# A change to a kernel

A Trainium2 kernel in raw Bass. Each change is traced through the code before it is run; then its result is given, and at the end why.

## The inputs

The reference program's inputs, by name, type and shape:

~~~text
x: float32 [8, 1024, 512]
condB_zX: float32 [8]
condB_zY: float32 [8]
condB_zR: float32 [8]
itok_B_0_2: int32 [8]
itok_B_0_7: int32 [8]
itok_B_0_6: int32 [8]
L1_cond_W1: float32 [512, 128]
L1_cond_b1: float32 [128]
L1_cond_v: float32 [128]
L2_cond_weight: float32 [8, 512, 512]
L2_cond_bias: float32 [8, 512]
L3_cond_down_w: float32 [8, 512, 128]
L3_cond_down_b: float32 [8, 128]
L3_cond_up_w: float32 [8, 128, 512]
L3_cond_up_b: float32 [8, 512]
L3_cond_ln_g: float32 [8, 512]
L3_cond_ln_b: float32 [8, 512]
~~~

## The kernel

This version passes the check below. Parts that the changes do not touch are left out, as marked.

~~~python
from contextlib import ExitStack
import numpy as np
import concourse.bass as bass
from concourse import mybir
F32 = mybir.dt.float32
F32R = mybir.dt.float32r
I32 = mybir.dt.int32
ALU = mybir.AluOpType
ACT = mybir.ActivationFunctionType
AX = mybir.AxisListType
P = 128
BIG = -1.0e30
EPS = 1e-5
TABLE = 7
Z_X, Z_Y, CENTRE, MINUS_R, IS_PREFIX, IS_POSTFIX, IS_CLOZE = range(7)
def wait_past(eng, sem, count):
    if isinstance(count, int) and count <= 0:
        return
    eng.wait_ge(sem, count)
class Chain:
    def __init__(self, sem, per_batch):
        self.sem, self.per_batch, self.n, self.base = sem, per_batch, 0, 0
    def start(self, batch):
        self.n, self.base = 0, batch * self.per_batch
    def mark(self, ins):
        ins.then_inc(self.sem, 1)
        self.n += 1
        return self.n
    def wait(self, eng, n=None):
        eng.wait_ge(self.sem, self.base + (self.n if n is None else n))
    def end(self):
        assert self.n == self.per_batch, (self.n, self.per_batch)
def build(nc, x, condB_zX, condB_zY, condB_zR, itok_B_0_2, itok_B_0_7, itok_B_0_6,
          L1_W1, L1_b1, L1_v, L2_w, L2_b, L3_dw, L3_db, L3_uw, L3_ub, L3_g, L3_b, out):
    B, S, D = x.shape
    A = L1_W1.shape[1]
    NJ = S // P
    KD = D // P
    NC = NJ // 2
    NSUB, NPROF = L2_w.shape[0], L3_dw.shape[0]
    assert A == P and NJ == 8 and KD == 4
    HALF = S // 2
    NB = NJ * NJ
    MASK = P + NB + NJ
    YB, XB, TB, OB = 3, 3, 2, 4
    with ExitStack() as ctx:
        def sb(name, shape, dt=F32):
            return ctx.enter_context(nc.sbuf_tensor(name, shape, dt))
        def ps(name, cols):
            return ctx.enter_context(nc.psum_tensor(name, [P, cols], F32))
        def sem(name):
            return ctx.enter_context(nc.semaphore(name))
# ... lines 53 to 55 left out
        bias_rows_on = sb("bias_rows_on", [P, P], F32R)
        ones = sb("ones", [P, P])
        v_rep = sb("v_rep", [P, P])
        v_col = sb("v_col", [P, 1])
        b1_col = sb("b1_col", [P, 1])
        w1 = sb("w1", [P, KD, A])
        minus_half = sb("minus_half", [P, 1])
        raw3 = sb("raw3", [P, 3, B])
        iota_i = sb("iota_i", [P, NJ], I32)
        tok_i = sb("tok_i", [P, B], I32)
        tok_f = sb("tok_f", [P, B])
        table = sb("table", [P, TABLE, B])
        xn = sb("xn", [P, 2, 2, D + 2])
# ... lines 69 to 79 left out
        x2f = sb("x2f", [P, 2, S])
        x1t, x2h, x2l = [], [], []
        for q in range(2):
            with nc.sbuf_tensor(f"x1t{q}", [P, KD, S], F32) as a:
# ... lines 84 to 92 left out
        wu = sb("wu", [P, D])
        wuh = sb("wuh", [P, D], F32R)
        wul = sb("wul", [P, D], F32R)
# ... lines 96 to 100 left out
        g_in = sb("g_in", [P, D])
        g_row = sb("g_row", [P, D])
        zf = x2f[:, 0, :]
        zh = sb("zh", [P, S], F32R)
        zl = sb("zl", [P, S], F32R)
        x3 = sb("x3", [P, XB, D])
        o_sb = sb("o_sb", [P, OB, D])
        stats = sb("stats", [P, TB, 6])
        mv = sb("mv", [P, TB, 2])
        ve = sb("ve", [P, TB])
        rstd = sb("rstd", [P, TB])
        carrier = sb("carrier", [P, 1])
        ys = [ps(f"y{i}", D) for i in range(YB)]
        NF = 5
        front_ps = ctx.enter_context(nc.psum_tensor("front_ps", [P, NF, 512], F32))
        pair_a = front_ps[:, 0:2, :].rearrange("p b n -> p (b n)")
        pair_b = front_ps[:, 2:4, :].rearrange("p b n -> p (b n)")
        cbank = front_ps[:, 4, :]
        SN, ZG = cbank[:, 0:NJ], cbank[:, NJ:2 * NJ]
        BZ = pair_a[:, 512:513]
        GROUPS = ((0, 3), (3, 6), (6, 8))
        GROUP_BANK = ((0, 1, 2), (3, 4, 2))
        NG = len(GROUPS)
        off = [0]
        def cols(n):
            off[0] += n
            return small[:, off[0] - n:off[0]]
        MI = cols(NJ)
        MDIAG, MCAR, M, NEGM = cols(NJ), cols(NJ), cols(NJ), cols(NJ)
        KM = cols(NB)
        ARG = cols(2 * NJ + NB)
        EX = cols(2 * NJ + NB)
        E_ROW, KAP, ALH = EX[:, 0:NJ], EX[:, NJ:NJ + NB], EX[:, NJ + NB:]
        ZD, CC, ZT, RZ, AL = cols(NJ), cols((KD + 1) * NJ), cols(NJ), cols(NJ), cols(NJ)
# ... lines 135 to 141 left out
        up_loaded = sem("up_loaded")
# ... lines 143 to 167 left out
        x2s = sem("x2s")
        x2h_ready = sem("x2h_ready")
        x2l_ready = sem("x2l_ready")
# ... lines 171 to 179 left out
        wuh_ready = sem("wuh_ready")
        wul_ready = sem("wul_ready")
# ... lines 182 to 184 left out
        g_ready = sem("g_ready")
        z_ps = sem("z_ps")
        zf_ready = sem("zf_ready")
        zl_ready = sem("zl_ready")
        y_ps = sem("y_ps")
        x3_ready = sem("x3_ready")
        u_ps = sem("u_ps")
        y_free = sem("y_free")
        ve_ready = sem("ve_ready")
        rstd_ready = sem("rstd_ready")
        fin_done = sem("fin_done")
        dve_front = sem("dve_front")
        dve_back = sem("dve_back")
        dve_setup = sem("dve_setup")
        pool_own = sem("pool_own")
        x_loaded = [sem("x_loaded0"), sem("x_loaded1")]
        stored = [sem(f"stored{i}") for i in range(OB)]
        CREDIT = NJ
        CONST_DMAS, CONST_MADE = 7, 4
        X_DMAS = [6] + [3] * (NC - 2) + [6]
        def x_count(n, c):
            return n * 16 * sum(X_DMAS[c % 2::2]) + 16 * sum(X_DMAS[c % 2:c + 1:2])
        def before(t, ring):
            return t - ring if t >= ring else max(u for u in range(NJ) if u % ring == t % ring) - NJ
        def half(h):
            return slice(h * HALF, (h + 1) * HALF)
        def blk(j):
            return slice(j * P, (j + 1) * P)
        DIFFUSE_AT = ((0, 1), (2,), (3,), (), (), (), (), ())
        def run(eng, program):
            program(None, 0, 0)
            with eng.Fori(0, B - 2, 2) as i:
                program(i, i + 1, 1)
                program(i + 1, i + 2, 0)
            program(B - 2, B - 1, 1)
            program(B - 1, None, 0)
        block = ctx.enter_context(nc.Block())
        @block.sync
        def _(sp):
            def col(a):
                return a.rearrange("(p o) -> p o", o=1)
            def spread(a):
                return a.rearrange("(o b) -> o b", o=1).to_broadcast([P, B])
            def load_constants():
                sp.dma_start(w1[:, :, :], L1_W1.rearrange("(k p) a -> p k a", p=P)).then_inc(const_in, 16)
                sp.dma_start(b1_col[:, :], col(L1_b1)).then_inc(const_in, 16)
                sp.dma_start(v_col[:, :], col(L1_v)).then_inc(const_in, 16)
                for q, z in enumerate((condB_zX, condB_zY, condB_zR)):
                    sp.dma_start(raw3[:, q, :], spread(z)).then_inc(const_in, 16)
                sp.dma_start(tok_i[:, :], spread(itok_B_0_2)).then_inc(const_in, 16)
# ... lines 235 to 237 left out
                def get(dst, lo, hi):
                    src = x[bass.ds(n, 1), lo:hi, :]
                    if hi - lo == size:
                        src = src.rearrange("b (j p) d -> p (b j) d", p=P)
                    else:
                        src = src.rearrange("b p d -> p (b d)")
                    sp.dma_start(dst, src).then_inc(x_loaded[sl], 16)
# ... lines 245 to 260 left out
            def token(tok, n, count):
                return sp.value_load(tok.rearrange("(o b) -> o b", o=1)[:, bass.ds(n, 1)],
                                     min_val=0, max_val=count - 1)
            def load_weights(n):
# ... lines 265 to 278 left out
                for q, (a, i) in enumerate(((L2_b, subject), (L3_b, profile), (L3_ub, profile))):
                    sp.dma_start(rows[:, q, :], a[bass.ds(i, 1), :].to_broadcast([P, D])
                                 ).then_inc(row_loaded, 16)
                wait_past(sp, wul_ready, n)
                wait_past(sp, g_ready, n)
                sp.dma_start(wu[:, :], L3_uw[bass.ds(profile, 1), :, :].rearrange("s p h -> p (s h)")
                             ).then_inc(up_loaded, 16)
                sp.dma_start(g_in[:, :], L3_g[bass.ds(profile, 1), :].to_broadcast([P, D])
                             ).then_inc(up_loaded, 16)
            def front(n):
                load_x(n, 0)
                load_x(n, 1)
                load_weights(n)
                load_x(n, 2)
                load_x(n, 3)
# ... lines 294 to 298 left out
        def _(pool):
            own = [0]
            def link(ins):
                own[0] += 1
                ins.then_inc(pool_own, 1)
                pool.wait_ge(pool_own, own[0])
            def constants():
                link(pool.memset(ident[:, :], 0.0))
                pool.affine_select(out=ident[:, :], in_=ident[:, :], compare_op=ALU.not_equal, fill=1.0,
                                   base=0, pattern=[[-1, P]], channel_multiplier=1).then_inc(const_made, 1)
                link(pool.memset(masks[:, :, :], 0.0))
                for kind, (op, sign) in enumerate(((ALU.is_ge, 1), (ALU.is_ge, -1), (ALU.not_equal, 1))):
                    own_block = masks[:, kind, 0:P]
                    link(pool.affine_select(out=own_block, in_=own_block, compare_op=op, fill=BIG,
                                            base=0, pattern=[[-sign, P]], channel_multiplier=sign))
                for kind, (op, sign) in enumerate(((ALU.is_gt, 1), (ALU.is_gt, -1), (ALU.not_equal, 1))):
                    pairs = masks[:, kind, P:P + NB].rearrange("p (a b) -> p a b", b=NJ)
                    link(pool.affine_select(out=pairs, in_=pairs, compare_op=op, fill=BIG, base=0,
                                            pattern=[[sign, NJ], [-sign, NJ]], channel_multiplier=0))
                count = [masks[:, kind, P + NB:MASK] for kind in range(3)]
                link(pool.iota(iota_i[:, :], pattern=[[P, NJ]], base=1, channel_multiplier=1))
                link(pool.tensor_copy(count[0], iota_i[:, :]))
                link(pool.tensor_scalar(count[1], count[0], -1.0, float(S + 1), ALU.mult, ALU.add))
                pool.memset(count[2], float(S - 1)).then_inc(const_made, 1)
                link(pool.memset(ones[:, :], 1.0))
                link(pool.memset(minus_half[:, :], -0.5))
                link(pool.memset(bias_rows_f[:, :], 0.0))
                link(pool.memset(bias_rows_f[0:1, :], 1.0))
                link(pool.memset(bias_rows_f[64:65, :], 1.0))
                pool.wait_ge(const_in, 16 * CONST_DMAS)
                pool.tensor_scalar(v_rep[:, :], ones[:, :], v_col[:, 0:1], 0.0, ALU.mult,
                                   ALU.add).then_inc(const_made, 2)
            def neighbours(n, c):
                sl = c % 2
                pool.wait_ge(x_loaded[sl], x_count(n, c))
                pool.tensor_tensor(xu[:, sl, :, :], xu[:, sl, :, :], xd[:, sl, :, :],
                                   ALU.add).then_inc(pool_b, 1)
                pool.wait_ge(halo, NC * n + c + 1)
                pool.wait_ge(pool_b, NC * n + c + 1)
                pool.tensor_tensor(xd[:, sl, :, :], xn[:, sl, :, 0:D], xn[:, sl, :, 2:D + 2],
                                   ALU.add).then_inc(pool_a, 1)
            def sum_rows(n):
                pool.wait_ge(row_loaded, 48 * n + 48)
                pool.tensor_tensor(rows[:, 0, :], rows[:, 0, :], rows[:, 1, :],
                                   ALU.add).then_inc(row_sum_ready, 1)
                pool.tensor_tensor(rows[:, 2, :], rows[:, 2, :], rows[:, 1, :],
                                   ALU.subtract).then_inc(row_sum_ready, 1)
            def bias_rest(n):
                wait_past(pool, rstd_ready, NJ * n)
                pool.wait_ge(row_sum_ready, 2 * n + 2)
                pool.wait_ge(bias_h, n + 1)
                rest = bias[64:P, :, :]
                pool.tensor_tensor(rest, rows[64:P, 0:3:2, :], rest.bitcast(F32),
                                   ALU.subtract).then_inc(bias_ready, 1)
                pool.wait_ge(bias_ready, n + 1)
            def root(b, t):
                r = t % TB
                pool.wait_ge(ve_ready, NJ * b + t + 1)
                pool.tensor_tensor(rstd[:, r:r + 1], ve[:, r:r + 1], minus_half[:, :],
                                   ALU.pow).then_inc(rstd_ready, 1)
            def program(b, n, q):
                for t in range(NJ):
                    if n is not None:
                        for c in DIFFUSE_AT[t]:
                            neighbours(n, c)
                    if n is not None and t == 3:
                        sum_rows(n)
                    if b is not None and t >= 1:
                        root(b, t - 1)
                if b is not None:
                    root(b, NJ - 1)
                if n is not None:
                    bias_rest(n)
            constants()
            run(pool, program)
        @block.tensor
        def _(pe):
            mm = pe.matmul
            def split_product(dst, parts, first, last):
                for q, (lhs, rhs) in enumerate(parts):
                    ins = mm(dst, lhs, rhs, start=first and q == 0, stop=last and q == len(parts) - 1,
                             skip_group_check=True)
                return ins
            def transpose_x1(n, c):
                pe.wait_ge(l0_done, NC * n + c + 1)
                wait_past(pe, *((wtl_ready, 2 * n), (wtl_ready, 2 * n), (x1t_ready, NC * n + 1),
                                (x1t_ready, NC * n + 2))[c])
                pair = (pair_a, pair_b)[c % 2]
                for k in range(KD):
                    for j in range(2):
                        ins = pe.transpose(pair[:, k * 2 * P + j * P:k * 2 * P + (j + 1) * P],
                                           x1[:, 2 * c + j, blk(k)], ident[:, :])
                ins.then_inc(xt_ps, 1)
            def score_hidden(n, q):
                pe.wait_ge(x1t_ready, NC * n + NC)
                for h in range(2):
                    for k in range(KD):
                        ins = mm(pair_a[:, half(h)], w1[:, k, :], x1t[q][:, k, half(h)],
                                 start=k == 0, stop=k == KD - 1)
                    ins.then_inc(h_ps, 1)
            def scores(n):
                for h in range(2):
                    pe.wait_ge(th_ready, 2 * n + h + 1)
                    mm(pair_b[:, half(h)], v_rep[:, :], th[:, half(h)], start=True, stop=True
                       ).then_inc(sc_ps, 1)
                wait_past(pe, x2s, KD * NG * n)
                for j in range(NJ):
                    ins = mm(SN[:, j:j + 1], th[:, blk(j)], v_col[:, :], start=True, stop=True)
                ins.then_inc(sn_ps, 1)
            def down_through_w(n):
                pe.wait_ge(wn_ready, n + 1)
                pe.wait_ge(th_ready, 2 * n + 2)
                for hb in range(KD):
                    for ob in range(KD):
                        ins = mm(pair_a[:, blk(hb)], wn[:, ob, blk(hb)], wd[:, ob, :],
                                 start=ob == 0, stop=ob == KD - 1)
                ins.then_inc(v_ps, 1)
                for ob in range(KD):
                    ins = mm(BZ, wd[:, ob, :], b_col[:, ob:ob + 1], start=ob == 0, stop=ob == KD - 1)
                ins.then_inc(bz_ps, 1)
            def block_sums(n):
                pe.wait_ge(ex_ready, n + 1)
                mm(ZG, ones[:, :], E_ROW, start=True, stop=True).then_inc(g_ps, 1)
            def transpose_w(n, q):
                pe.wait_ge(*((x2s, KD * NG * (n + 1)), (zf_ready, 4 * n + 4))[q])
                pair = (pair_b, pair_a)[q]
                for hb in (2 * q, 2 * q + 1):
                    for ob in range(KD):
                        o = (hb % 2) * D + ob * P
                        ins = pe.transpose(pair[:, o:o + P], wn[:, ob, blk(hb)], ident[:, :])
                ins.then_inc(wt_ps, 1)
            def transpose_p(n):
                pe.wait_ge(pn_ready, n + 1)
                pe.wait_ge(vl_ready, n + 1)
                pe.wait_ge(bz_ready, n + 1)
                for j in range(NJ):
                    ins = pe.transpose(pair_a[:, blk(j)], pn[:, blk(j)], ident[:, :])
                ins.then_inc(pt_ps, 1)
            def transpose_alpha(n):
                pe.wait_ge(al_ready, n + 1)
                pe.wait_ge(sb_read, n + 1)
                for j in range(NJ):
                    ins = pe.transpose(pair_b[:, blk(j)], AL[:, j:j + 1].to_broadcast([P, P]), ident[:, :])
                ins.then_inc(al_ps, 1)
            def pool_own_block(n, k):
                for g, (j0, j1) in enumerate(GROUPS):
                    last = [u for u in range(NG * k + g)
                            if GROUP_BANK[u // NG % 2][u % NG] == GROUP_BANK[k % 2][g]]
                    if last:
                        pe.wait_ge(x2s, KD * NG * n + last[-1] + 1)
                    else:
                        pe.wait_ge(*((pt_ready, n + 1) if k == 0 and g < 2 else (alb_ready, n + 1)))
                    for j in range(j0, j1):
                        o = (j - j0) * (P + 1)
# ... lines 453 to 455 left out
            def adapter_down(n, q):
                pe.wait_ge(x2s, KD * NG * n + 2 * NG + 2)
                pe.wait_ge(vl_ready, n + 1)
                for h in range(2):
                    for k in range(KD):
                        if h == 0:
                            pe.wait_ge(x2l_ready, KD * n + k + 1)
                        ins = split_product(pair_a[:, half(h)], (
                            (vh[:, k, :], x2h[q][:, k, half(h)]), (vl[:, k, :], x2h[q][:, k, half(h)]),
                            (vh[:, k, :], x2l[q][:, k, half(h)])), k == 0, k == KD - 1)
                    ins.then_inc(z_ps, 1)
# ... lines 467 to 479 left out
            def adapter_up(b, t):
                y = ys[t % YB]
                pe.wait_ge(x3_ready, NJ * b + t + 1)
                if t == 0:
                    pe.wait_ge(wul_ready, b + 1)
                if t % (NJ // 2) == 0:
                    pe.wait_ge(zl_ready, 2 * b + t // (NJ // 2) + 1)
                mm(y[:, :], bias_rows_on[:, :], bias[:, 1, :], start=False, stop=False, skip_group_check=True)
                ins = split_product(y[:, :], ((zh[:, blk(t)], wuh[:, :]), (zh[:, blk(t)], wul[:, :]),
                                              (zl[:, blk(t)], wuh[:, :])), False, True)
                ins.then_inc(u_ps, 1)
            def program(b, n, q):
                for t in range(NJ):
                    if b is not None:
                        linear(b, 1 - q, t)
                    if n is not None:
                        if t == 1:
                            transpose_x1(n, 0)
                            transpose_x1(n, 1)
                        if t == 2:
                            transpose_x1(n, 2)
                        if t == 3:
                            transpose_x1(n, 3)
                            score_hidden(n, q)
                        if t == 4:
                            scores(n)
                            down_through_w(n)
                        if t == 5:
                            block_sums(n)
                        if t == 6:
                            transpose_p(n)
                            transpose_alpha(n)
                            pool_own_block(n, 0)
                            pool_own_block(n, 1)
                        if t == 7:
                            pool_own_block(n, 2)
                            pool_own_block(n, 3)
                    if b is not None and t >= 1:
                        adapter_up(b, t - 1)
                if n is not None:
                    transpose_w(n, 0)
                if b is not None:
                    adapter_up(b, NJ - 1)
                if n is not None:
                    adapter_down(n, q)
                    transpose_w(n, 1)
# ... lines 526 to 529 left out
        def _(act):
            def copy(dst, src):
                return act.activation(dst, src, ACT.Identity)
            def centre(n, c):
                sl = c % 2
                act.wait_ge(x_loaded[sl], x_count(n, c))
                copy(xn[:, sl, :, 0:D + 2:D + 1], xn[:, sl, :, 2:D:D - 3]).then_inc(halo, 1)
                act.wait_ge(cur_ready, n + 1)
                wait_past(act, p_mm, KD * n)
                act.activation(x1[:, 2 * c:2 * c + 2, :], xn[:, sl, :, 1:D + 1], ACT.Identity,
                               bias=cur[:, CENTRE:CENTRE + 1], scale=cur[:, MINUS_R:MINUS_R + 1]
                               ).then_inc(c_done, 1)
            def keep_x1t(n, q, c):
                act.wait_ge(xt_ps, NC * n + c + 1)
                wait_past(act, y_ps, NJ * (n - 1))
                pair = (pair_a, pair_b)[c % 2]
                copy(x1t[q][:, :, c * 2 * P:(c + 1) * 2 * P],
                     pair[:, :].rearrange("p (k q) -> p k q", k=KD)).then_inc(x1t_ready, 1)
            def hidden(n):
                wait_past(act, p_mm, KD * n)
                for h in range(2):
                    act.wait_ge(h_ps, 2 * n + h + 1)
                    act.activation(th[:, half(h)], pair_a[:, half(h)], ACT.Tanh,
                                   bias=b1_col[:, 0:1]).then_inc(th_ready, 1)
            def exps(n):
                act.wait_ge(arg_ready, n + 1)
                wait_past(act, g_ps, n)
                act.activation(EX, ARG, ACT.Exp).then_inc(ex_ready, 1)
                act.wait_ge(negm_ready, n + 1)
                for j in range(NJ):
                    ins = act.activation(pn[:, blk(j)], pn[:, blk(j)], ACT.Exp, bias=NEGM[:, j:j + 1],
                                         accum_out=ZD[:, j:j + 1])
                ins.then_inc(p_exp, 1)
            def round_v(n):
                act.wait_ge(v_ps, n + 1)
                wait_past(act, z_ps, 2 * n)
                copy(vh[:, :, :], pair_a[:, 0:KD * P].rearrange("p (k q) -> p k q", k=KD)
                     ).then_inc(vh_ready, 1)
            def round_w(n, q):
                act.wait_ge(wt_ps, 2 * n + q + 1)
                wait_past(act, y_ps, NJ * n)
                copy(wth[:, 2 * q:2 * q + 2, :], (pair_b, pair_a)[q].rearrange(
                    "p (k q) -> p k q", k=2)).then_inc(wth_ready, 1)
            def round_up(n):
                act.wait_ge(up_loaded, 32 * n + 32)
                wait_past(act, u_ps, NJ * n)
                copy(wuh[:, :], wu[:, :]).then_inc(wuh_ready, 1)
                act.wait_ge(row_sum_ready, 2 * n + 2)
                copy(bias[:, :, :], rows[:, 0:3:2, :]).then_inc(bias_h, 1)
            def keep_p(n):
                act.wait_ge(pt_ps, n + 1)
                copy(pt[:, :, P], E_ROW)
                copy(pt[:, :, 0:P], pair_a.rearrange("p (j l) -> p j l", l=P)).then_inc(pt_ready, 1)
                act.wait_ge(al_ps, n + 1)
                wait_past(act, x2s, KD * NG * n)
                copy(alb[:, :], pair_b[:, :]).then_inc(alb_ready, 1)
            def round_x2(n, q, k):
                act.wait_ge(x2s, NG * (KD * n + k + 1))
                copy(x2h[q][:, k, :], x2f[:, k % 2, :]).then_inc(x2h_ready, 1)
            def adapter_relu(n):
                act.wait_ge(bz_ready, n + 1)
                for h in range(2):
                    act.wait_ge(z_ps, 2 * n + h + 1)
                    act.activation(zf[:, half(h)], pair_a[:, half(h)], ACT.Relu,
                                   bias=bz[:, 0:1]).then_inc(zf_ready, 1)
                    act.activation(zh[:, half(h)], pair_a[:, half(h)], ACT.Relu,
                                   bias=bz[:, 0:1]).then_inc(zf_ready, 1)
            def keep_x3(b, t):
                act.wait_ge(y_ps, NJ * b + t + 1)
                act.wait_ge(fin_done, NJ * b + before(t, XB) + 1 + CREDIT)
                copy(x3[:, t % XB, :], ys[t % YB][:, :]).then_inc(x3_ready, 1)
            def store(b, t):
                act.wait_ge(fin_done, NJ * b + t + 1 + CREDIT)
                act.dma_start(out[bass.ds(b, 1), blk(t), :].rearrange("b p d -> p (b d)"),
                              o_sb[:, t % OB, :]).then_inc(stored[t % OB], 16)
            def program(b, n, q):
                for t in range(NJ):
                    if n is not None:
                        for c in DIFFUSE_AT[t]:
                            centre(n, c)
                    if b is not None:
                        keep_x3(b, t)
                        if t >= 3:
                            store(b, t - 3)
                    if n is not None:
                        if t == 1:
                            keep_x1t(n, q, 0)
                            keep_x1t(n, q, 1)
                        if t == 2:
                            keep_x1t(n, q, 2)
                        if t == 3:
                            keep_x1t(n, q, 3)
                            hidden(n)
                        if t == 4:
                            round_v(n)
                            exps(n)
                        if t == 6:
                            keep_p(n)
                            round_x2(n, q, 0)
                            round_x2(n, q, 1)
                        if t == 7:
                            round_x2(n, q, 2)
                            round_x2(n, q, 3)
                if b is not None:
                    store(b, NJ - 3)
                if n is not None:
                    round_w(n, 0)
                    round_up(n)
                if b is not None:
                    store(b, NJ - 2)
                    store(b, NJ - 1)
                if n is not None:
                    adapter_relu(n)
                    round_w(n, 1)
            act.wait_ge(const_in, 16 * CONST_DMAS)
            run(act, program)
            for q in range(OB):
                act.wait_ge(stored[q], 16 * (B * NJ // OB) + 16)
        @block.vector
        def _(dve):
            front = Chain(dve_front, 24 + NC * 2)
            back = Chain(dve_back, 2 * NJ)
            def by_j(a):
                return a.rearrange("p (a b) -> p a b", b=NJ)
            def make_table():
                made = [0]
                def link(ins):
                    made[0] += 1
                    ins.then_inc(dve_setup, 1)
                    dve.wait_ge(dve_setup, made[0])
                dve.wait_ge(const_in, 16 * CONST_DMAS)
                zx, zy, zr = (raw3[:, q, :] for q in range(3))
                link(dve.tensor_copy(tok_f[:, :], tok_i[:, :]))
                link(dve.tensor_copy(table[:, Z_X:Z_Y + 1, :], raw3[:, 0:2, :]))
                link(dve.tensor_scalar(table[:, MINUS_R, :], zr, -1.0, None, ALU.mult))
                link(dve.tensor_scalar(table[:, IS_PREFIX, :], tok_f[:, :], 0.0, None, ALU.is_equal))
                link(dve.tensor_scalar(table[:, IS_POSTFIX, :], tok_f[:, :], 1.0, None, ALU.is_equal))
                centre, cloze = table[:, CENTRE, :], table[:, IS_CLOZE, :]
                link(dve.tensor_scalar(centre, zx, -2.0, 1.0, ALU.mult, ALU.add))
                link(dve.scalar_tensor_tensor(out=centre, in0=zy, scalar=-2.0, in1=centre,
                                              op0=ALU.mult, op1=ALU.add))
                link(dve.tensor_tensor(centre, centre, zr, ALU.add))
                link(dve.tensor_scalar(cloze, table[:, IS_PREFIX, :], -1.0, 1.0, ALU.mult, ALU.add))
                link(dve.tensor_tensor(cloze, cloze, table[:, IS_POSTFIX, :], ALU.subtract))
                dve.wait_ge(const_made, CONST_MADE)
                dve.tensor_copy(bias_rows_on[:, :], bias_rows_f[:, :]).then_inc(table_made, 1)
            def take_scalars(n):
# ... lines 677 to 683 left out
                for kind, col in ((1, IS_POSTFIX), (0, IS_PREFIX)):
                    front.wait(dve)
                    front.mark(dve.scalar_tensor_tensor(
                        out=mask[:, :], in0=masks[:, kind, :], scalar=cur[:, col:col + 1],
                        in1=mask[:, :], op0=ALU.mult, op1=ALU.add))
            def diffuse(n, c):
# ... lines 690 to 694 left out
                dve.wait_ge(pool_b, NC * n + c + 1)
                front.wait(dve)
                front.mark(dve.scalar_tensor_tensor(out=o, in0=xd[:, sl, :, :], scalar=cur[:, Z_X:Z_X + 1],
                                                    in1=o, op0=ALU.mult, op1=ALU.add))
                front.wait(dve)
                dve.scalar_tensor_tensor(out=o, in0=xu[:, sl, :, :], scalar=cur[:, Z_Y:Z_Y + 1],
                                         in1=o, op0=ALU.mult, op1=ALU.add).then_inc(l0_done, 1)
            def add_identity(n):
                dve.wait_ge(wt_loaded, 64 * n + 64)
                diagonal = wn[:, :, :].rearrange("p k h -> p (k h)")
                for k in range(KD):
                    d = diagonal[:, k * (D + P):k * (D + P) + P]
                    ins = dve.tensor_tensor(d, d, ident[:, :], ALU.add)
                ins.then_inc(wn_ready, 1)
            def maxima(n):
# ... lines 710 to 720 left out
                ins.then_inc(sb_read, 1)
                front.wait(dve)
                front.mark(dve.tensor_reduce(MDIAG, pn[:, :].rearrange("p (j l) -> p j l", l=P),
                                             AX.X, ALU.max))
                dve.wait_ge(sb_read, n + 1)
                mi_all = MI.rearrange("p (o i) -> p o i", o=1).to_broadcast([P, NJ, NJ])
                front.mark(dve.tensor_tensor(by_j(KM), by_j(mask[:, P:P + NB]), mi_all, ALU.add))
                front.wait(dve)
                front.mark(dve.tensor_reduce(MCAR, by_j(KM), AX.X, ALU.max))
                front.wait(dve)
                front.mark(dve.tensor_tensor(M, MDIAG, MCAR, ALU.max))
                front.wait(dve)
                wait_past(dve, p_exp, n)
                dve.tensor_scalar(NEGM, M, -1.0, None, ALU.mult).then_inc(negm_ready, 1)
                dve.wait_ge(sn_ps, n + 1)
                front.mark(dve.tensor_tensor(ARG[:, 0:NJ], SN, MI, ALU.subtract))
                mcar_all = MCAR.rearrange("p (j o) -> p j o", o=1).to_broadcast([P, NJ, NJ])
                front.mark(dve.tensor_tensor(by_j(ARG[:, NJ:NJ + NB]), by_j(KM), mcar_all, ALU.subtract))
                dve.tensor_tensor(ARG[:, NJ + NB:], MCAR, M, ALU.subtract).then_inc(arg_ready, 1)
            def rest_v(n):
                dve.wait_ge(vh_ready, n + 1)
                dve.tensor_tensor(vl[:, :, :], pair_a[:, 0:KD * P].rearrange("p (k q) -> p k q", k=KD),
                                  vh[:, :, :].bitcast(F32), ALU.subtract).then_inc(vl_ready, 1)
            def probabilities(n):
                dve.wait_ge(g_ps, n + 1)
                dve.wait_ge(ex_ready, n + 1)
                front.mark(dve.tensor_tensor(prod[:, 0, :, :], ZG.rearrange("p (o i) -> p o i", o=1
                                             ).to_broadcast([P, NJ, NJ]), by_j(KAP), ALU.mult))
                front.wait(dve)
                dve.tensor_reduce(CC[:, 0:NJ], prod[:, 0, :, :], AX.X, ALU.add).then_inc(cc_ready, 1)
                dve.wait_ge(cc_ready, n + 1)
                front.mark(dve.tensor_tensor(ZT, ALH, CC[:, 0:NJ], ALU.mult))
                dve.wait_ge(p_exp, n + 1)
                front.wait(dve)
                front.mark(dve.tensor_tensor(ZT2, ZT, ZD, ALU.add))
                front.wait(dve)
                front.mark(dve.tensor_tensor(ZT, ZT2, mask[:, P + NB:MASK], ALU.mult))
                front.wait(dve)
                front.mark(dve.reciprocal(RZ, ZT))
                front.wait(dve)
                wait_past(dve, al_ps, n)
                dve.tensor_tensor(AL, ALH, RZ, ALU.mult).then_inc(al_ready, 1)
                for j in range(NJ):
                    ins = dve.scalar_tensor_tensor(out=pn[:, blk(j)], in0=pn[:, blk(j)],
# ... lines 765 to 767 left out
            def adapter_bias(n):
                dve.wait_ge(bz_ps, n + 1)
                wait_past(dve, zf_ready, 4 * n)
                dve.tensor_tensor(bz[:, :], BZ, bd_col[:, :], ALU.add).then_inc(bz_ready, 1)
            def rest_w(n, q):
                dve.wait_ge(wth_ready, 2 * n + q + 1)
                dve.tensor_tensor(wtl[:, 2 * q:2 * q + 2, :], (pair_b, pair_a)[q].rearrange(
                    "p (k q) -> p k q", k=2), wth[:, 2 * q:2 * q + 2, :].bitcast(F32),
                    ALU.subtract).then_inc(wtl_ready, 1)
            def rest_up(n):
                dve.wait_ge(wuh_ready, n + 1)
                dve.tensor_tensor(wul[:, :], wu[:, :], wuh[:, :].bitcast(F32),
                                  ALU.subtract).then_inc(wul_ready, 1)
                dve.wait_ge(up_loaded, 32 * n + 32)
                dve.tensor_copy(g_row[:, :], g_in[:, :]).then_inc(g_ready, 1)
            def carry_terms(n, k):
                dve.wait_ge(p_mm, KD * n + k + 1)
                for g, (j0, j1) in enumerate(GROUPS):
                    sums = front_ps[:, GROUP_BANK[k % 2][g], 0:(j1 - j0) * (P + 1)].rearrange(
                        "p (o i c) -> p o i c", o=1, c=P + 1)[:, :, :, P]
                    ins = dve.tensor_tensor(prod[:, k % 2, :, j0:j1], sums.to_broadcast([P, NJ, j1 - j0]),
                                            by_j(KAP)[:, :, j0:j1], ALU.mult)
                front.mark(ins)
            def add_carry(n, k):
                front.wait(dve)
                carry = CC[:, (k + 1) * NJ:(k + 2) * NJ]
                front.mark(dve.tensor_reduce(carry, prod[:, k % 2, :, :], AX.X, ALU.add))
                wait_past(dve, x2h_ready, KD * n + k - 1)
                wait_past(dve, x2l_ready, KD * n + k - 1)
                if k == 0:
                    dve.wait_ge(alb_ready, n + 1)
                    wait_past(dve, zl_ready, 2 * n)
                front.wait(dve)
                for g, (j0, j1) in enumerate(GROUPS):
                    for j in range(j0, j1):
                        o = (j - j0) * (P + 1)
                        ins = dve.scalar_tensor_tensor(
                            out=x2f[:, k % 2, blk(j)], in0=alb[:, blk(j)], scalar=carry[:, j:j + 1],
                            in1=front_ps[:, GROUP_BANK[k % 2][g], o:o + P], op0=ALU.mult, op1=ALU.add)
                    ins.then_inc(x2s, 1)
            def rest_x2(n, q, k):
                dve.wait_ge(x2h_ready, KD * n + k + 1)
                dve.wait_ge(x2s, NG * (KD * n + k + 1))
                dve.tensor_tensor(x2l[q][:, k, :], x2f[:, k % 2, :], x2h[q][:, k, :].bitcast(F32),
                                  ALU.subtract).then_inc(x2l_ready, 1)
            def rest_z(n):
                for h in range(2):
                    dve.wait_ge(zf_ready, 4 * n + 2 * h + 2)
                    dve.tensor_tensor(zl[:, half(h)], zf[:, half(h)], zh[:, half(h)].bitcast(F32),
                                      ALU.subtract).then_inc(zl_ready, 1)
            def normalise(b, t):
                y, r = ys[t % YB], t % TB
                if t == 0:
                    back.start(b)
                dve.wait_ge(u_ps, NJ * b + t + 1)
                back.mark(dve.bn_stats(stats[:, r, :], y[:, :]))
                if t == 0:
                    back.wait(dve)
                    dve.memset(carrier[:, :], 0.0)
                else:
                    finish(b, t - 1)
                back.mark(dve.bn_aggr(mv[:, r, :], stats[:, r, :]))
                back.wait(dve)
                dve.tensor_scalar(ve[:, r:r + 1], mv[:, r, 1:2], EPS, None, ALU.add).then_inc(ve_ready, 1)
                dve.wait_ge(g_ready, b + 1)
                dve.wait_ge(stored[t % OB], 16 * (NJ // OB * b + t // OB) + 16)
                dve.scalar_tensor_tensor(out=o_sb[:, t % OB, :], in0=y[:, :], scalar=mv[:, r, 0:1], in1=g_row[:, :],
                                         op0=ALU.subtract, op1=ALU.mult).then_inc(y_free, 1)
            def finish(b, t):
                r = t % TB
                dve.wait_ge(rstd_ready, NJ * b + t + 1)
                dve.wait_ge(y_free, NJ * b + t + 1 + CREDIT)
                dve.wait_ge(x3_ready, NJ * b + t + 1)
                back.wait(dve)
                dve.scalar_tensor_tensor(out=o_sb[:, t % OB, :], in0=o_sb[:, t % OB, :], scalar=rstd[:, r:r + 1],
                                         in1=x3[:, t % XB, :], op0=ALU.mult, op1=ALU.add
                                         ).then_inc(fin_done, 1)
            def program(b, n, q):
                for t in range(NJ):
                    if n is not None:
                        if t == 0:
                            take_scalars(n)
                        for c in DIFFUSE_AT[t]:
                            diffuse(n, c)
                        if t == 3:
                            add_identity(n)
                        if t == 4:
                            maxima(n)
                            rest_v(n)
                            adapter_bias(n)
                        if t == 5:
                            probabilities(n)
                        if t == 6:
                            carry_terms(n, 0)
                            add_carry(n, 0)
                            carry_terms(n, 1)
                            rest_x2(n, q, 0)
                            add_carry(n, 1)
                        if t == 7:
                            carry_terms(n, 2)
                            rest_x2(n, q, 1)
                            add_carry(n, 2)
                            carry_terms(n, 3)
                            rest_x2(n, q, 2)
                            add_carry(n, 3)
                            rest_x2(n, q, 3)
                    if b is not None and t >= 1:
                        normalise(b, t - 1)
                if n is not None:
                    rest_w(n, 0)
                if b is not None:
                    normalise(b, NJ - 1)
                    finish(b, NJ - 1)
                if n is not None:
                    rest_up(n)
                    rest_z(n)
                    rest_w(n, 1)
                    front.end()
            dve.sem_inc(y_free, CREDIT)
            dve.sem_inc(fin_done, CREDIT)
            for slot in range(OB):
# ... lines 889 to 891 left out
_INS = ["x", "condB_zX", "condB_zY", "condB_zR", "itok_B_0_2", "itok_B_0_7", "itok_B_0_6",
        "L1_cond_W1", "L1_cond_b1", "L1_cond_v", "L2_cond_weight", "L2_cond_bias", "L3_cond_down_w",
        "L3_cond_down_b", "L3_cond_up_w", "L3_cond_up_b", "L3_cond_ln_g", "L3_cond_ln_b"]
def kernel(**inputs):
# ... lines 896 to 899 left out
    for name in _INS:
        a = np.ascontiguousarray(inputs[name])
        arrays[f"in_{name}"] = a
        args.append(nc.dram_tensor(f"in_{name}", a.shape, mybir.dt.from_np(a.dtype),
                                   kind="ExternalInput").ap())
    out = nc.dram_tensor("out_0", inputs["x"].shape, F32, kind="ExternalOutput").ap()
# ... lines 906 to 908 left out
~~~

## The check

Each version is built for the chip and then run in the instruction-level simulator with its race detector on. The run must end, and the outputs must be finite and agree with the reference within bounds. A version can fail by a data race, a semaphore race, a deadlock, NaN or inf, wrong values, a read of memory that it has not written, or a refusal by the build. The simulator fills memory that was never written with NaN and refuses most reads of bytes that still belong to an earlier tile.

## Change 1, to the kernel above

~~~diff
--- before.py
+++ after.py
@@ -59,7 +59,6 @@
         v_col = sb("v_col", [P, 1])
         b1_col = sb("b1_col", [P, 1])
         w1 = sb("w1", [P, KD, A])
-        minus_half = sb("minus_half", [P, 1])
         raw3 = sb("raw3", [P, 3, B])
         iota_i = sb("iota_i", [P, NJ], I32)
         tok_i = sb("tok_i", [P, B], I32)
@@ -108,6 +107,7 @@
         stats = sb("stats", [P, TB, 6])
         mv = sb("mv", [P, TB, 2])
         ve = sb("ve", [P, TB])
+        minus_half = sb("minus_half", [P, 1])
         rstd = sb("rstd", [P, TB])
         carrier = sb("carrier", [P, 1])
         ys = [ps(f"y{i}", D) for i in range(YB)]
@@ -190,8 +190,10 @@
         x3_ready = sem("x3_ready")
         u_ps = sem("u_ps")
         y_free = sem("y_free")
+        mv_ready = sem("mv_ready")
         ve_ready = sem("ve_ready")
         rstd_ready = sem("rstd_ready")
+        scaled = sem("scaled")
         fin_done = sem("fin_done")
         dve_front = sem("dve_front")
         dve_back = sem("dve_back")
@@ -344,7 +346,9 @@
                 pool.tensor_tensor(rows[:, 2, :], rows[:, 2, :], rows[:, 1, :],
                                    ALU.subtract).then_inc(row_sum_ready, 1)
             def bias_rest(n):
-                wait_past(pool, rstd_ready, NJ * n)
+                pool.wait_ge(wul_ready, n + 1)
+                pool.wait_ge(x2l_ready, KD * n + KD)
+                wait_past(pool, fin_done, NJ * n + CREDIT)
                 pool.wait_ge(row_sum_ready, 2 * n + 2)
                 pool.wait_ge(bias_h, n + 1)
                 rest = bias[64:P, :, :]
@@ -353,9 +357,26 @@
                 pool.wait_ge(bias_ready, n + 1)
             def root(b, t):
                 r = t % TB
+                pool.wait_ge(mv_ready, NJ * b + t + 1)
+                pool.tensor_scalar(ve[:, r:r + 1], mv[:, r, 1:2], EPS, None, ALU.add
+                                   ).then_inc(ve_ready, 1)
                 pool.wait_ge(ve_ready, NJ * b + t + 1)
                 pool.tensor_tensor(rstd[:, r:r + 1], ve[:, r:r + 1], minus_half[:, :],
                                    ALU.pow).then_inc(rstd_ready, 1)
+            def finish(b, t):
+                o = o_sb[:, t % OB, :]
+                pool.wait_ge(scaled, NJ * b + t + 1)
+                pool.wait_ge(x3_ready, NJ * b + t + 1)
+                pool.tensor_tensor(o, o, x3[:, t % XB, :], ALU.add).then_inc(fin_done, 1)
+            def rest_up(n):
+                pool.wait_ge(wuh_ready, n + 1)
+                pool.tensor_tensor(wul[:, :], wu[:, :], wuh[:, :].bitcast(F32),
+                                   ALU.subtract).then_inc(wul_ready, 1)
+            def rest_x2(n, q, k):
+                pool.wait_ge(x2h_ready, KD * n + k + 1)
+                pool.wait_ge(x2s, NG * (KD * n + k + 1))
+                pool.tensor_tensor(x2l[q][:, k, :], x2f[:, k % 2, :], x2h[q][:, k, :].bitcast(F32),
+                                   ALU.subtract).then_inc(x2l_ready, 1)
             def program(b, n, q):
                 for t in range(NJ):
                     if n is not None:
@@ -363,11 +384,19 @@
                             neighbours(n, c)
                     if n is not None and t == 3:
                         sum_rows(n)
+                    if n is not None and t == 7:
+                        for k in range(3):
+                            rest_x2(n, q, k)
                     if b is not None and t >= 1:
                         root(b, t - 1)
+                        finish(b, t - 1)
+                if n is not None:
+                    rest_x2(n, q, 3)
                 if b is not None:
                     root(b, NJ - 1)
+                    finish(b, NJ - 1)
                 if n is not None:
+                    rest_up(n)
                     bias_rest(n)
             constants()
             run(pool, program)
@@ -574,6 +603,8 @@
                 act.wait_ge(up_loaded, 32 * n + 32)
                 wait_past(act, u_ps, NJ * n)
                 copy(wuh[:, :], wu[:, :]).then_inc(wuh_ready, 1)
+                act.wait_ge(fin_done, NJ * n + CREDIT)
+                copy(g_row[:, :], g_in[:, :]).then_inc(g_ready, 1)
                 act.wait_ge(row_sum_ready, 2 * n + 2)
                 copy(bias[:, :, :], rows[:, 0:3:2, :]).then_inc(bias_h, 1)
             def keep_p(n):
@@ -598,6 +629,11 @@
                 act.wait_ge(y_ps, NJ * b + t + 1)
                 act.wait_ge(fin_done, NJ * b + before(t, XB) + 1 + CREDIT)
                 copy(x3[:, t % XB, :], ys[t % YB][:, :]).then_inc(x3_ready, 1)
+            def scale(b, t):
+                o = o_sb[:, t % OB, :]
+                act.wait_ge(rstd_ready, NJ * b + t + 1)
+                act.wait_ge(y_free, NJ * b + t + 1 + CREDIT)
+                act.activation(o, o, ACT.Identity, scale=rstd[:, t % TB:t % TB + 1]).then_inc(scaled, 1)
             def store(b, t):
                 act.wait_ge(fin_done, NJ * b + t + 1 + CREDIT)
                 act.dma_start(out[bass.ds(b, 1), blk(t), :].rearrange("b p d -> p (b d)"),
@@ -609,8 +645,10 @@
                             centre(n, c)
                     if b is not None:
                         keep_x3(b, t)
-                        if t >= 3:
-                            store(b, t - 3)
+                        if t >= 2:
+                            scale(b, t - 2)
+                        if t >= 4:
+                            store(b, t - 4)
                     if n is not None:
                         if t == 1:
                             keep_x1t(n, q, 0)
@@ -631,13 +669,17 @@
                             round_x2(n, q, 2)
                             round_x2(n, q, 3)
                 if b is not None:
-                    store(b, NJ - 3)
+                    scale(b, NJ - 2)
+                    store(b, NJ - 4)
                 if n is not None:
                     round_w(n, 0)
-                    round_up(n)
                 if b is not None:
+                    scale(b, NJ - 1)
+                    store(b, NJ - 3)
                     store(b, NJ - 2)
                     store(b, NJ - 1)
+                if n is not None:
+                    round_up(n)
                 if n is not None:
                     adapter_relu(n)
                     round_w(n, 1)
@@ -648,7 +690,7 @@
         @block.vector
         def _(dve):
             front = Chain(dve_front, 24 + NC * 2)
-            back = Chain(dve_back, 2 * NJ)
+            back = Chain(dve_back, NJ)
             def by_j(a):
                 return a.rearrange("p (a b) -> p a b", b=NJ)
             def make_table():
@@ -774,12 +816,6 @@
                 dve.tensor_tensor(wtl[:, 2 * q:2 * q + 2, :], (pair_b, pair_a)[q].rearrange(
                     "p (k q) -> p k q", k=2), wth[:, 2 * q:2 * q + 2, :].bitcast(F32),
                     ALU.subtract).then_inc(wtl_ready, 1)
-            def rest_up(n):
-                dve.wait_ge(wuh_ready, n + 1)
-                dve.tensor_tensor(wul[:, :], wu[:, :], wuh[:, :].bitcast(F32),
-                                  ALU.subtract).then_inc(wul_ready, 1)
-                dve.wait_ge(up_loaded, 32 * n + 32)
-                dve.tensor_copy(g_row[:, :], g_in[:, :]).then_inc(g_ready, 1)
             def carry_terms(n, k):
                 dve.wait_ge(p_mm, KD * n + k + 1)
                 for g, (j0, j1) in enumerate(GROUPS):
@@ -805,11 +841,6 @@
                             out=x2f[:, k % 2, blk(j)], in0=alb[:, blk(j)], scalar=carry[:, j:j + 1],
                             in1=front_ps[:, GROUP_BANK[k % 2][g], o:o + P], op0=ALU.mult, op1=ALU.add)
                     ins.then_inc(x2s, 1)
-            def rest_x2(n, q, k):
-                dve.wait_ge(x2h_ready, KD * n + k + 1)
-                dve.wait_ge(x2s, NG * (KD * n + k + 1))
-                dve.tensor_tensor(x2l[q][:, k, :], x2f[:, k % 2, :], x2h[q][:, k, :].bitcast(F32),
-                                  ALU.subtract).then_inc(x2l_ready, 1)
             def rest_z(n):
                 for h in range(2):
                     dve.wait_ge(zf_ready, 4 * n + 2 * h + 2)
@@ -821,27 +852,15 @@
                     back.start(b)
                 dve.wait_ge(u_ps, NJ * b + t + 1)
                 back.mark(dve.bn_stats(stats[:, r, :], y[:, :]))
-                if t == 0:
-                    back.wait(dve)
-                    dve.memset(carrier[:, :], 0.0)
-                else:
-                    finish(b, t - 1)
-                back.mark(dve.bn_aggr(mv[:, r, :], stats[:, r, :]))
                 back.wait(dve)
-                dve.tensor_scalar(ve[:, r:r + 1], mv[:, r, 1:2], EPS, None, ALU.add).then_inc(ve_ready, 1)
+                dve.memset(carrier[:, :], 0.0)
+                dve.bn_aggr(mv[:, r, :], stats[:, r, :]).then_inc(mv_ready, 1)
+                dve.wait_ge(mv_ready, NJ * b + t + 1)
                 dve.wait_ge(g_ready, b + 1)
                 dve.wait_ge(stored[t % OB], 16 * (NJ // OB * b + t // OB) + 16)
-                dve.scalar_tensor_tensor(out=o_sb[:, t % OB, :], in0=y[:, :], scalar=mv[:, r, 0:1], in1=g_row[:, :],
-                                         op0=ALU.subtract, op1=ALU.mult).then_inc(y_free, 1)
-            def finish(b, t):
-                r = t % TB
-                dve.wait_ge(rstd_ready, NJ * b + t + 1)
-                dve.wait_ge(y_free, NJ * b + t + 1 + CREDIT)
-                dve.wait_ge(x3_ready, NJ * b + t + 1)
-                back.wait(dve)
-                dve.scalar_tensor_tensor(out=o_sb[:, t % OB, :], in0=o_sb[:, t % OB, :], scalar=rstd[:, r:r + 1],
-                                         in1=x3[:, t % XB, :], op0=ALU.mult, op1=ALU.add
-                                         ).then_inc(fin_done, 1)
+                dve.scalar_tensor_tensor(out=o_sb[:, t % OB, :], in0=y[:, :], scalar=mv[:, r, 0:1],
+                                         in1=g_row[:, :], op0=ALU.subtract, op1=ALU.mult
+                                         ).then_inc(y_free, 1)
             def program(b, n, q):
                 for t in range(NJ):
                     if n is not None:
@@ -861,25 +880,19 @@
                             carry_terms(n, 0)
                             add_carry(n, 0)
                             carry_terms(n, 1)
-                            rest_x2(n, q, 0)
                             add_carry(n, 1)
                         if t == 7:
                             carry_terms(n, 2)
-                            rest_x2(n, q, 1)
                             add_carry(n, 2)
                             carry_terms(n, 3)
-                            rest_x2(n, q, 2)
                             add_carry(n, 3)
-                            rest_x2(n, q, 3)
                     if b is not None and t >= 1:
                         normalise(b, t - 1)
                 if n is not None:
                     rest_w(n, 0)
                 if b is not None:
                     normalise(b, NJ - 1)
-                    finish(b, NJ - 1)
                 if n is not None:
-                    rest_up(n)
                     rest_z(n)
                     rest_w(n, 1)
                     front.end()
~~~

### Trace

**Step 1. The hunks in order.**
- `minus_half` moves later in the SBUF allocation, same shape.
- New semaphores are `mv_ready` and `scaled`.
- Pool `bias_rest`: the wait on `rstd_ready` is replaced by `wul_ready`, `x2l_ready` and `fin_done` waits.
- Pool `root` gains the EPS add (`mv` to `ve`). New Pool `finish`, `rest_up` and `rest_x2` come from the vector engine, and the Pool program now calls them.
- Scalar `round_up` gains the `g_in` to `g_row` copy. New `scale` works in place on `o_sb`. Stores shift by one step and `round_up` moves after the last store.
- Vector: `back` shrinks to `NJ`; `rest_up`, `rest_x2`, `finish` and the EPS add leave. `normalise` is rewritten.

**Step 2. Names, shapes and engine rules.** `minus_half` is still written by Pool `constants` and read by `root`. The Pool operands `mv`, `ve`, `o_sb`, `x3`, `wul`, `wu`, `wuh`, `x2f`, `x2l` and `x2h` are all SBUF, so the Trainium skill's PSUM page, which bars this engine from PSUM, is kept. `scale=rstd[...]` is a [P,1] SBUF scale, a form the scalar engine takes. Pool already has a subtract with `bitcast(F32)` in `bias_rest`. SBUF growth is zero.

**Step 3. Chain counts.** `back` has one mark per `normalise`, from `bn_stats`; eight calls give 8 = `NJ`. `back.start(b)` runs at t = 0, and `back.wait` then waits for 8b+t+1. No printed line calls `back.end`. `front` keeps 24 + 8, since the moved functions marked nothing. Closed.

**Step 4. `normalise` on the vector engine.** `bn_stats` is marked and waited on, then `memset(carrier)`, then `bn_aggr` increments `mv_ready`. `dve.wait_ge(mv_ready, NJ*b+t+1)` precedes use of `mv[:, r, 0:1]`. Could the repeated `memset(carrier)` race with itself? Both are writes on one engine, and the first tile's own `mv_ready` wait and the next tile's `back.wait` separate them. `bn_aggr` does not touch `carrier`.

`mv` slot r = t % 2. Its rewrite at t+2 needs Pool's read of `mv[:, r, 1:2]` in `root(t)` complete. What orders that? The vector engine at t+2 waits on `u_ps` ≥ 8b+t+3, `g_ready`, and `stored`. The `bn_aggr` precedes the `stored` wait of its own tile. Does `u_ps` for t+2 imply `root(t)` done? `u_ps`(t+2) follows `adapter_up(t+2)`, which waits on `x3_ready` t+3. `keep_x3(t+2)` waits on `fin_done` of `before(t+2, 3)` = t−1 for t+2 ≥ 3, which only covers tile t−1. However, the scalar program is in order: at step t+2 it issues `keep_x3(b,t+2)` first, then `scale(b,t)`. So `keep_x3(t+2)` precedes the scalar wait on `rstd_ready` for t. That line does not close it.

Other paths: the vector engine at t+1 waited on `stored[(t+1)%4]`, which for t+1 covers the store of tile t−3. That gives no `root(t)` either. So tile t+2's `bn_aggr` needs another link from `root(t)`.

**Step 5. Following that question through the tensor engine.** `ys` has three buffers. `linear(b, 1-q, t)` is left out; it presumably waits on `y_free`, for tile t−3. The tensor program order is `linear(t)`, then `adapter_up(t-1)`. `adapter_up(t+2)` comes after `linear(t+3)`, which would need `y_free` for tile t; `y_free`(t) is incremented by the vector engine itself after its `mv_ready` wait, not by Pool. So `y_free` says nothing about `root(t)`.

Front work adds links only in steps with n: Pool at steps 1, 2, 3 and 7. In `program(B - 1, None, 0)` n is None, so none exist there.

**Step 6. The earlier code at the same place.** There `finish(b, t-1)` waited on `rstd_ready` of t−1 before `bn_aggr(t)`. Also `mv` was read only by the vector engine. Both are removed: the wait on `rstd_ready` left the vector engine. The new cross-engine read of `mv` by Pool needs a wait before rewrite, two tiles later.

**Step 7. Numbers, last program, b = B−1, n None.** Take t = 3, slot 1, rewriting tile 1's `mv`. `bn_aggr(3)` needs `u_ps` ≥ 8b+4. `adapter_up(3)` needs `x3_ready` ≥ 8b+4. `keep_x3(3)` waits on `fin_done ≥ 8b + before(3,3) + 1 + 8` = 8b+9, that is tile 0 finished. In scalar order before `keep_x3(3)` stands the step-2 `scale(b, 0)`, which waits on `rstd_ready ≥ 8b+1`. Tile 1's `rstd_ready` (8b+2) is first waited on by `scale(b,1)` in step 3, after `keep_x3(3)`. Pool after `finish(0)` runs `root(1)`, whose `tensor_scalar` reads `mv` slot 1. Its increment of `ve_ready` is awaited only by Pool. Hence `bn_aggr(3)` is ordered after `finish(0)` but not after the read in `root(1)`.

In-order issue on Pool does not help, because `finish(0)` precedes `root(1)`.

**Step 8. Does `stored` or the DMA close it?** The vector engine before tile 3's `bn_aggr` has passed `stored[2] ≥ 16*(2b+0)+16` for t = 2. With the start credits (lines left out), that covers stores through the previous batch, tile 6. Tile 1 of this batch is not covered. `g_ready` is b+1, constant through the batch. No printed wait remains on the vector engine; `linear`'s unseen waits could only matter if they waited on `ve_ready`, `rstd_ready`, `scaled` or `fin_done`. The first two existed but had no such use needed by the old code; `scaled` is new and has no edit in `linear`. `fin_done` for tile t would be needed; `linear` writes `ys`, whose release is `y_free`.

**Step 9. The same question for `ve` and `rstd`.** `ve` is written and read on Pool: `root(t+2)` rewrites `ve` after `root(t)`'s `pow`. `finish(t)` waits on `scaled` t+1, and scaled follows `rstd_ready`, so the `pow` is complete. `rstd` slot rewrite at t+2: scale read of tile t precedes `scaled`, awaited by `finish(t)`. Both close on `pool.wait_ge(scaled, ...)`.

**Step 10. `o_sb`, `x3`, `g_row`.** `scale` waits on `y_free`, `finish` on `scaled`, `store` on `fin_done`, and the rewrite on `stored`. `x3` reuse waits on `fin_done` of t−3. `g_row` is rewritten after `fin_done ≥ 8n+8`, all tiles before n; at n = 0 the credit of 8 satisfies it. `g_in` reload waits on `g_ready`. All hold.

**Step 11. `x2f`, `wul` and deadlock.** `add_carry(k)` waits on `x2l_ready` ≥ 4n+k−1, covering chunk k−2. `wul` is rewritten after `wuh_ready`, which follows `u_ps ≥ 8n`. `zf = x2f[:,0,:]` is written after `z_ps`, which follows all `x2l_ready`. Pool at step 7 runs `rest_x2` 0..2 before `root(6)`; chunk 2 needs `x2s` from the vector engine at step 7, which comes after `normalise(5)`. That needs only `stored` of tile 1 and `u_ps` of tile 5, and `finish(5)` ran at Pool step 6. The scalar `round_x2(2)` at step 7 follows `keep_x3(7)`, needing tile 4 finished, `scale(5)` and `store(3)`. No cycle. At the tail, `rest_x2(3)` needs the vector engine's step 7 `add_carry(3)` and the scalar's step 7 `round_x2(3)`, both before tail waits. `rest_up` waits on `wuh_ready`, which `round_up` raises after its waits on `up_loaded` and `u_ps`; `round_up`'s wait on `fin_done` for tile 7, already issued by Pool, comes after that. No cycle.

**Step 12. Weighing.** The unordered pair is Pool's read of `mv[:, r, 1:2]` in `root(t)` against `bn_aggr(mv[:, r, :])` of tile t+2. In timing the read usually runs well earlier, but the race detector judges ordering, and the printed lines show none. No deadlock or value fault was found. The forecast is a data race on `mv`, with residual doubt from the left-out waits in `linear`.

Verdict before the run: it fails with a data race (chance of passing: 22 in 100).

### Result

The version failed with a data race.

~~~text
RaceCondition: Single-core race (core 0)
WRITE(mv) without proper synchronization with prior op READ(mv) which is Pool instruction #321, but this WRITE is only synchronized with Pool instructions through #320.
Prior Instruction I-816 :  PL TensorScalarPtr wait:S[mv_ready]>=57 out=[dt.float32@ve_set:[[2, 128], [1, 1]]] in=[dt.float32@mv_set+1:[[4, 128], [1, 1]], 0.00001] op0=AluOpType.add reverse0=False op1=AluOpType.bypass reverse1=False apply_transpose=False is_tensor_scalar_addr=False is_scalar_tensor_tensor=False is_tensor_tensor_scan=False negate_second_output=False  update:S[ve_ready]++1
Current Instruction I-4454 : DVE BNStatsAggregate out=[dt.float32@mv_set:[[4, 128], [1, 2]]] in=[dt.float32@stats_set:[[12, 128], [1, 6]]]  update:S[mv_ready]++1
~~~

## Trying a fix

Steps 4 to 8 found this. `mv_ready`>=57 on Pool instruction #321 is 8*7+0+1: `root(7, 0)` reading slot 0. The vector `bn_aggr` reusing it, likely tile 2's, is covered only through #320. It needs a wait on `ve_ready` for tile t - `TB`.

~~~diff
--- before.py
+++ after.py
@@ -855,4 +855,6 @@
                 back.wait(dve)
                 dve.memset(carrier[:, :], 0.0)
+                if t >= TB:
+                    dve.wait_ge(ve_ready, NJ * b + t - TB + 1)
                 dve.bn_aggr(mv[:, r, :], stats[:, r, :]).then_inc(mv_ready, 1)
                 dve.wait_ge(mv_ready, NJ * b + t + 1)
~~~

`ve_ready` counts the Pool reads of `mv`, so count 8b+t-1 puts `root(t-2)` before the rewrite. For t below `TB`, `u_ps` already follows `wul_ready` b+1, which Pool raises after the previous batch's last `root`. No count changes. `root(t-2)` needs only earlier `mv_ready` and scalar steps already passed by `u_ps`, so no cycle appears. A second fault hidden by this one, perhaps touching left-out lines, remains the main risk. Chance of passing: 80 in 100.

The patched version passed the check.

The pass bears out that the rewrite of `mv` lacked an order after Pool's EPS add; the patched version was not run on a chip. The wait cures the race and keeps the whole change, giving up the freedom of `bn_aggr` to run past the EPS add of `root(t-2)`. The forecast's "needs only earlier `mv_ready` and scalar steps" is false: Pool's `neighbours` and `sum_rows` wait on loads before some `root` calls.

## Why change 1 failed

The rule is that engines order only through semaphores, as the Trainium skill's page "Trainium Architecture — The Big Picture" states. So a ring slot may be rewritten once the writer is ordered, by a wait or a chain of waits, after the signal of its reader on another engine. In the first kernel the EPS add stood on the vector engine, so Pool never read `mv` and that engine's own waits protected the slot. A late Pool would take another tile's variance on a chip too (not run).

The trace in hindsight. Steps 4 to 8 decided it. Step 7's tile 1 against tile 3 is likewise unordered in the last program; the message shows slot 0 instead.

Step 5 is false in "Pool at steps 1, 2, 3 and 7": `DIFFUSE_AT` also gives step 0 two chunks, and `rest_x2(n, q, 3)`, `rest_up` and `bias_rest` follow the loop. Its `linear(t+3)` does not exist for t = 5, since `adapter_up(7)` follows the loop; what it says of `y_free` still holds. Step 10's "`fin_done` of t−3" holds only from t = 3: for t = 0, 1 and 2, `before(t, XB)` names tiles 6, 7 and 5 of the batch before, the last users of those slots, so its conclusion stands. Step 11's "needs only" leaves out the wait of `normalise(5)` on `g_ready`, which tile 0 of the same batch has already passed.

Step 8's argument about `linear` rested on left-out lines, and step 12's "usually runs well earlier" is a guess. The failure settles the `linear` doubt for the reported read: no hidden wait ordered it. The patched version's pass bears out the later deadlock checks for that run, and no second fault showed.

To carry over. When a read moves to another engine, find the wait, direct or through another engine, that orders the next writer of that ring slot after the read. Check it also in the last program, where the front stages and their incidental waits are absent.
